# A change to a kernel

A Trainium2 kernel in raw Bass. Each change is traced through the code before it is run; then its result is given, and at the end why.

## The inputs

The reference program's inputs, by name, type and shape:

~~~text
x: float32 [16, 256, 256]
ctx_1024: float32 [16, 120, 256]
mask_Bx1xSxS2_ik1: int32 [16, 1, 256, 120]
L0_attn_pos_emb: float32 [2048, 256]
L0_attn_global_memory: float32 [1, 64, 256]
L0_attn_conv_w: float32 [256, 256, 4]
L0_attn_conv_b: float32 [256]
L0_attn_gate_w: float32 [512, 256]
L0_attn_gate_b: float32 [256]
L0_attn_out_w: float32 [256, 256]
L0_attn_out_b: float32 [256]
L0_xattn_Wq: float32 [256, 256]
L0_xattn_Wk: float32 [256, 256]
L0_xattn_Wv: float32 [256, 256]
L0_xattn_Wo: float32 [256, 256]
L0_ffn_router_w: float32 [8, 256]
L0_ffn_w1: float32 [8, 512, 256]
L0_ffn_w2: float32 [8, 256, 512]
L0_ffn_w3: float32 [8, 512, 256]
~~~

## The kernel

This version passes the check below. Parts that the changes do not touch are left out, as marked.

~~~python
from contextlib import ExitStack
import numpy as np
import concourse.bass as bass
from concourse import mybir
F32 = mybir.dt.float32
BF16 = mybir.dt.bfloat16
I32 = mybir.dt.int32
U32 = mybir.dt.uint32
ALU = mybir.AluOpType
ACT = mybir.ActivationFunctionType
AX_X = mybir.AxisListType.X
P = 128
D = 256
DT = D // P
H = 16
HD = D // H
HU = H // DT
NB = 16
S = 256
# ... lines 20 to 23 left out
KX = 120
E = 8
# ... lines 26 to 38 left out
Q_PARTS = (0, 0, 0, 1, 1, 2)
K_PARTS = (0, 1, 2, 0, 1, 0)
SLOTS = len(Q_PARTS)
KS = SLOTS * HD
KX_ROWS = KS + HU
class Memory:
    def __init__(self, nc, a, ctx):
# ... lines 46 to 48 left out
        self.neg_ident = self.sb("neg_ident", [P, P], BF16)
        self.eps = self.sb("eps", [P, 4])
        self.scores = [self.ps(f"ps_scores{i}", [P, HU, P]) for i in range(2)]
        self.turn = self.ps("ps_turn", [P, HU, P])
# ... lines 53 to 65 left out
        self.cross_in, self.q_made, self.q_read, self.q_stored, self.mask_in, self.zero_done = (
            self.sem(n) for n in ("cross_in", "q_made", "q_read", "q_stored", "mask_in", "zero_done"))
        self.q_stacked, self.k_stacked = ([self.sem(f"{n}{i}") for i in range(3)] for n in ("q_stacked", "k_stacked"))
# ... lines 69 to 71 left out
    def sb(self, name, shape, dt=F32, ctx=None):
        return (ctx or self.ctx).enter_context(self.nc.sbuf_tensor(name, shape, dt))
    def ps(self, name, shape):
        return self.ctx.enter_context(self.nc.psum_tensor(name, shape, F32))
    def sem(self, name):
        return self.ctx.enter_context(self.nc.semaphore(name))
# ... lines 78 to 87 left out
def self_attention(m, ctx):
    nc, a = m.nc, m.a
    sb = lambda n, s, dt=F32: m.sb(n, s, dt, ctx)
    sem = lambda n: m.sem("sa_" + n)
    UPR = 2 * DT * NT
    OPR = UPR // 2
    R = 2
    NP = NB // R
    GK = 3 * G
    pos = sb("pos", [P, NT, D])
    conv_w = m.taps
    conv_b = sb("conv_b", [P, D])
    gate_w = sb("gate_w", [P, 2 * DT, D])
    gate_b = sb("gate_b", [P, DT])
    out_w = sb("out_w", [P, DT, D])
    out_b = sb("out_b", [P, D])
    w = [sb(f"w{i}", [P, NT, D]) for i in range(4)]
    wT = sb("wT", [P, DT, R, S])
    wp = sb("wp", [P, 3, DT, R, S], BF16)
    rest = sb("rest", [P, DT, S])
    gn = sb("gn", [P, D])
# ... lines 109 to 111 left out
    qs, ks = ([first[:].rearrange("k (h r t) -> k h r t", h=H, r=R), sb(n, [k, H, R, S], BF16)[:]]
              for first, n, k in ((m.q_stack, "qs1", KX_ROWS), (m.k_stack, "ks1", KS)))
    gs = [sb(f"gs{i}", [KX_ROWS, H, GK], BF16) for i in range(2)]
    vl = [sb(f"vl{i}", [P, NT, H, 2 * HD]) for i in range(2)]
    vg = [sb(f"vg{i}", [P, H, 2 * HD]) for i in range(2)]
# ... lines 117 to 120 left out
    att = [[sb(f"att{n}{kind}", [P, D]) for kind in range(2)] for n in range(NT)]
    memory = att[1][1]
    attT = sb("attT", [P, 2 * DT, S])
    tanhT = sb("tanhT", [P, DT, S])
# ... lines 125 to 142 stand in the diff
        sem(n) for n in ("stepped", "mv_done", "rstd_done", "norm_done", "w_done"))
    wT_made, wT_read, w_first, w_split = (sem(n) for n in ("wT_made", "wT_read", "w_first", "w_split"))
    row0_stored, w_stored = sem("row0_stored"), sem("w_stored")
    row0_stacked, w_stacked, g_stacked = (
        [sem(f"{n}{i}") for i in range(3)] for n in ("row0_stacked", "w_stacked", "g_stacked"))
    vl_done, xb_done, vg_done = sem("vl_done"), sem("xb_done"), sem("vg_done")
    mem_made, mem_read, conv_made, conv_read, gT_made, gT_read = (
        sem(n) for n in ("mem_made", "mem_read", "conv_made", "conv_read", "gT_made", "gT_read"))
    g_first, g_split, g_stored = (sem(n) for n in ("g_first", "g_split", "g_stored"))
    scored, maxed, shifted, exped, valued, out_copied = (
        sem(n) for n in ("scored", "maxed", "shifted", "exped", "valued", "out_copied"))
    max_turned, max_copied = sem("max_turned"), sem("max_copied")
    back_made, back_read, att_made, att_read = (
        sem(n) for n in ("back_made", "back_read", "att_made", "att_read"))
    gate_made, diff_done, tanh_done, half_done, mixed, proj_made, proj_read = (
        sem(n) for n in ("gate_made", "diff_done", "tanh_done", "half_done", "mixed", "proj_made", "proj_read"))
    ctx_in = [sem("ctx_in0"), sem("ctx_in1")]
# ... lines 160 to 166 stand in the diff
    def global_unit(b, s):
        return UPR // 2 * b + s // 2
    def sync_program(sp):
        x_t = a["x"].rearrange("b (n p) d -> p (b n) d", p=P)
# ... lines 171 to 175 left out
        def stack(dst, scratch, parts, loaded, before, under_way, paced=True):
            for s, part in enumerate(parts):
                if paced and (s > 2 or under_way):
                    sp.wait_ge(loaded[s % 3], before + 16 * (s // 3))
                sp.dma_start(dst[s:KS:SLOTS], scratch[part].rearrange("(h d) t -> d h t", d=HD))\
                    .then_inc(loaded[s % 3], 16)
        def stack_first_pair(r, stored, stacked, paced):
            rows = w_scr[0][:, :, r * S:(r + 1) * S]
            sp.wait_ge(w_split, 3 * r + 3)
            sp.dma_start(rows.rearrange("c (k p) t -> p c k t", p=P), wp[:, :, :, r, :]).then_inc(stored, 16)
            sp.wait_ge(stored, 16)
            stack(qs[0][:, :, r, :], rows, Q_PARTS, stacked, 0, False, paced)
            if r > 0:
                stack(ks[0][:, :, r, :], rows, K_PARTS, stacked, 32, True, paced)
        def stack_w(p):
            i = p % 2
            sp.wait_ge(w_split, 3 * R * (p + 1))
# ... lines 193 to 197 left out
            if p > 1:
                sp.wait_ge(shifted, R * UPR * (p - 1))
            stack(qs[i].rearrange("k h r t -> k h (r t)"), w_scr[i], Q_PARTS, w_stacked, 64 * p, False)
            stack(ks[i].rearrange("k h r t -> k h (r t)"), w_scr[i], K_PARTS, w_stacked, 64 * p + 32, True)
        def stack_g(p):
            i = p % 2
            sp.wait_ge(g_split, 3 * p + 3)
            if p > 0:
                for loaded in g_stacked:
                    sp.wait_ge(loaded, 32 * p)
            sp.dma_start(g_scr[i].rearrange("c (k p) t -> p c k t", p=P), gp[:]).then_inc(g_stored, 16)
# ... lines 209 to 215 stand in the diff
            sp.dma_start(ctx_n[c % 2][:], a["ctx"][c]).then_inc(ctx_in[c % 2], 16)
        def store_keys_values(c):
            sp.wait_ge(k_split, 3 * c + 3)
            sp.dma_start(m.k_scr[:, :, c, :].rearrange("c (k p) t -> p c k t", p=P), kp[:]).then_inc(k_stored, 16)
# ... lines 220 to 229 left out
        def stack_cross_keys():
            sp.wait_ge(k_stored, 16 * R)
            sp.wait_ge(shifted, R * UPR * (NP - 1))
            for s, part in enumerate(K_PARTS):
                if s > 2:
                    sp.wait_ge(m.k_stacked[s % 3], 16)
                sp.dma_start(m.ks[0][s:KS:SLOTS].rearrange("k h r t -> k h (r t)"),
                             m.k_scr[part, :, 0:R, :].rearrange("(h d) r t -> d h (r t)", d=HD))\
                    .then_inc(m.k_stacked[s % 3], 16)
        def stack_cross_queries(r):
            sp.wait_ge(w_split, 3 * (NB + r) + 3)
            sp.dma_start(m.q_scr[r].rearrange("c (k p) t -> p c k t", p=P), wp[:, :, :, r, :]).then_inc(m.q_stored, 16)
            sp.wait_ge(m.q_stored, 16 * r + 16)
            stack(m.qs[r], m.q_scr[r], Q_PARTS, m.q_stacked, 32 * r, r > 0)
        sp.dma_start(m.xres[:, 0:NT, :], x_t[:, 0:NT, :]).then_inc(x_first, 16)
        sp.dma_start(pos[:], a["pos_emb"][0:S].rearrange("(n p) d -> p n d", p=P)).then_inc(first_in, 16)
        sp.dma_start(m.ident[:], a["ident"]).then_inc(first_in, 16)
# ... lines 247 to 263 stand in the diff
        for p in range(1, NP):
            if p < NP - 1:
                load_x(p + 1)
            stack_w(p)
# ... lines 268 to 284 left out
    def gpsimd_program(pool):
        def deviations(c):
# ... lines 287 to 292 left out
            pool.tensor_tensor(rstd[i][:], rstd[i][:], m.eps[:, 0:1].unsqueeze(1).broadcast_to((P, NT, 1)),
                               ALU.pow).then_inc(rstd_done, 1)
        def add_pos(c):
            pool.wait_ge(norm_done, NT * c + NT)
            pool.tensor_tensor(w[c % 4][:], w[c % 4][:], pos[:], ALU.add).then_inc(w_done, 1)
        def add_out_bias(c):
# ... lines 299 to 309 stand in the diff
            pool.wait_ge(w_split, 3 * c + 2)
            pool.tensor_tensor(wp[:, 2, :, r, :], rest[:], wp[:, 1, :, r, :], ALU.subtract).then_inc(w_split, 1)
        def values_of(c):
            i, g = c % 2, slice(0, G) if c % R == 0 else slice(G, P)
            pool.wait_ge(w_done, c + 1)
            if c > 1:
                pool.wait_ge(valued, UPR * (c - 1))
            pool.tensor_copy(vl[i][:, :, :, 0:HD], w[c % 4][:].rearrange("p n (h d) -> p n h d", d=HD))\
                .then_inc(vl_done, 1)
            pool.wait_ge(conv_read, c // R + 1)
            pool.wait_ge(vl_done, c + 1)
            pool.tensor_copy(vg[i][g, :, 0:HD], gn[g, :].rearrange("p (h d) -> p h d", d=HD)).then_inc(vg_done, 1)
            pool.wait_ge(vg_done, c + 1)
        def split_g(p):
            pool.wait_ge(g_first, p + 1)
            pool.tensor_tensor(grest[:], gT[:], gp[:, 0, :, :], ALU.subtract).then_inc(g_split, 1)
            pool.wait_ge(g_split, 3 * p + 1)
            pool.tensor_copy(gp[:, 1, :, :], grest[:]).then_inc(g_split, 1)
# ... lines 328 to 334 stand in the diff
            pool.wait_ge(k_split, 3 * c + 1)
            pool.tensor_copy(kp[:, 1, :, :], krest[:]).then_inc(k_split, 1)
            pool.wait_ge(k_split, 3 * c + 2)
            pool.tensor_tensor(kp[:, 2, :, :], krest[:], kp[:, 1, :, :], ALU.subtract).then_inc(k_split, 1)
# ... lines 339 to 351 left out
        pool.memset(rowmax[1][:], 0.0).then_inc(pool_set, 1)
# ... lines 353 to 355 left out
        pool.wait_ge(first_in, N_FIRST)
        split_w(1)
        pool.wait_ge(conv_in, N_CONV)
        pool.wait_ge(w_split, 6)
        pool.tensor_copy(vg[0][G:P, :, 0:HD], memory[G:P, :].rearrange("p (h d) -> p h d", d=HD)).then_inc(pool_set, 1)
        pool.wait_ge(pool_set, 9)
        pool.tensor_copy(vg[1][0:G, :, 0:HD], memory[0:G, :].rearrange("p (h d) -> p h d", d=HD)).then_inc(pool_set, 1)
        for i in range(2):
            pool.wait_ge(pool_set, 10 + i)
            pool.tensor_copy(gs[i][KS:, :, :].rearrange("j (f h) g -> j f h g", f=DT),
                             m.ident[KS:KX_ROWS, KS:KX_ROWS].unsqueeze(1).unsqueeze(3).broadcast_to((HU, DT, HU, GK)))\
                .then_inc(pool_set, 1)
# ... lines 368 to 375 stand in the diff
            add_out_bias(c)
        for b in range(NB + 1):
            ahead, nxt, even = b + 3 < NB, b // R + 1 < NP, b % R == 0
# ... lines 379 to 384 left out
            if b + 1 < NB:
                values_of(b + 1)
# ... lines 387 to 403 left out
    def tensor_program(pe):
# ... lines 405 to 434 left out
        def scores(b, s):
            n, kind, f = unit(s)
            p, r, U = b // R, b % R, UPR * b + s
            i = p % 2
            if s == 0 and b == 0:
                for loaded in row0_stacked:
# ... lines 441 to 446 left out
            for h in range(HU):
                mm = pe.matmul(m.scores[0][:, h, :], ks[i][:, f * HU + h, r, n * P:(n + 1) * P],
                               qs[i][0:KS, f * HU + h, r, n * P:(n + 1) * P], start=(h % 4 == 0), stop=False,
                               skip_group_check=True)
            mm.then_inc(scored, 1)
        def queries_scores(b, s):
            n, kind, f = unit(s)
            p, r, U = b // R, b % R, UPR * b + s
            i = p % 2
            if s == 1:
                for loaded in g_stacked:
                    pe.wait_ge(loaded, 32 * p + 32)
            if U > 1:
                pe.wait_ge(maxed, U - 1)
            for h in range(HU):
                mm = pe.matmul(m.turn[:, h, :], qs[i][0:KS, f * HU + h, r, n * P:(n + 1) * P],
                               gs[i][0:KS, f * HU + h, r * G:r * G + P], start=(h % 4 == 0), stop=(h % 4 == 3),
                               skip_group_check=True)
            mm.then_inc(scored, 1)
        def turn_max(b, s):
            U = UPR * b + s
            pe.wait_ge(maxed, U + 1)
            if U > 1:
# ... lines 470 to 477 stand in the diff
            i = p % 2
            pe.wait_ge(max_copied, global_unit(b, s) + 1)
            for h in range(HU):
                mm = pe.matmul(m.scores[1][:, h, :], gs[i][:, f * HU + h, r * G:r * G + P],
                               qs[i][:, f * HU + h, r, n * P:(n + 1) * P], start=(h % 4 == 0), stop=(h % 4 == 3),
                               skip_group_check=True)
            mm.then_inc(shifted, 1)
        def subtract_max(b, s):
            pe.wait_ge(maxed, UPR * b + s + 1)
            for h in range(HU):
                mm = pe.matmul(m.scores[0][:, h, :], rowmax[0][:, h:h + 1].broadcast_to((P, P)),
                               m.neg_ident[:], start=False, stop=(h % 4 == 3), skip_group_check=True)
            mm.then_inc(shifted, 1)
        def values(b, s):
            n, kind, f = unit(s)
            i, U = b % 2, UPR * b + s
            if s == 0:
                pe.wait_ge(vl_done, b + 1)
                pe.wait_ge(vg_done, b + 1)
            if U == 0:
                pe.wait_ge(k_read, 1)
                pe.wait_ge(v_read, 1)
            elif kind == 0:
                pe.wait_ge(out_copied, U // 2)
            pe.wait_ge(exped, U + 1)
            for h in range(HU):
                v = vg[i][:, f * HU + h, :] if kind else vl[i][:, n, f * HU + h, :]
                j = h % 4
                mm = pe.matmul(m.out[32 * j:32 * j + 32, 2 * kind + h // 4, :], v, probs[s % 2][:, h, :], start=True,
                               stop=True, tile_position=(0, 32 * j), skip_group_check=True)
            mm.then_inc(valued, 1)
        def turn_back(b, n, kind, bank):
            pe.wait_ge(out_copied, OPR * b + 2 * n + 2)
            for f in range(2):
                for g in range(2):
                    mm = pe.transpose(bank[:, (2 * f + g) * P:(2 * f + g + 1) * P], outT[2 * n + f][:, 2 * kind + g, :],
                                      m.ident[:])
            mm.then_inc(back_made, 1)
        def turn_att(b, n, bank):
            pe.wait_ge(back_read, OPR * b + 2 * n + 2)
            for kind in range(2):
                for k in range(DT):
                    c = (kind * DT + k) * P
# ... lines 521 to 526 stand in the diff
                    mm = pe.matmul(m.misc[:, o * S:(o + 1) * S], gate_w[:, c, o * P:(o + 1) * P], attT[:, c, :],
                                   start=(c == 0), stop=(c == 2 * DT - 1))
            mm.then_inc(gate_made, 1)
        def project(b):
            pe.wait_ge(mixed, b + 1)
            for n in range(NT):
                for k in range(DT):
                    mm = pe.matmul(m.misc[:, n * D:(n + 1) * D], mixT[:, k, n * P:(n + 1) * P], out_w[:, k, :],
                                   start=(k == 0), stop=(k == DT - 1))
            mm.then_inc(proj_made, 1)
        def turn_c(c, bank):
            pe.wait_ge(ctx_in[c % 2], 16 * (c // 2 + 1))
            for k in range(DT):
                mm = pe.transpose(bank[:, k * KX:(k + 1) * KX], ctx_n[c % 2][:, k * P:(k + 1) * P],
                                  m.ident[0:KX, 0:KX])
            mm.then_inc(cT_made, 1)
        def keys_values(c, bank):
            pe.wait_ge(cT_read, c + 1)
            for o in range(DT):
                for k in range(DT):
                    pe.matmul(bank[:, o * KX:(o + 1) * KX], wk[:, k, o * P:(o + 1) * P], cT[:, k, :],
                              start=(k == 0), stop=(k == DT - 1))
            for k in range(DT):
                mm = pe.matmul(bank[0:KX, DT * KX:DT * KX + D], cT[:, k, :], wv[:, k, :], start=(k == 0),
# ... lines 551 to 553 left out
        pe.wait_ge(first_in, N_FIRST)
        turn_w(0, m.misc)
        turn_w(1, side[1])
        pe.wait_ge(conv_in, N_CONV)
        for k in range(DT):
            mm = pe.transpose(side[0][:, k * G:(k + 1) * G], memory[0:G, k * P:(k + 1) * P], m.ident[0:G, 0:G])
# ... lines 560 to 563 left out
        pe.wait_ge(rest_in, N_REST)
        keys_values(0, whole_out)
        pe.wait_ge(dve_set, 1)
        scores(0, 0)
        for b in range(NB + 1):
            p = b // R
            some, more, old, even, nxt = b < NB, b < NB - 1, b > 0, b % R == 0, b // R + 1 < NP
            last = b // R == NP - 1
            if some:
                if old:
                    pe.wait_ge(att_read, NT * (b - 1) + 1)
                else:
                    pe.wait_ge(mem_read, 1)
                    pe.wait_ge(wT_read, 2)
                queries_scores(b, 1)
                subtract_max(b, 0)
            if more:
                if old:
                    pe.wait_ge(proj_read, b - 1)
                else:
                    pe.wait_ge(gT_read, 1)
                turn_c(b + 1, m.misc)
            if old:
                values(b - 1, UPR - 1)
# ... lines 588 to 593 stand in the diff
                    turn_w(b + 2, m.misc)
                else:
                    turn_g(p + 1)
            elif last:
                pe.wait_ge(proj_read, b - 1)
                cross_queries(1)
# ... lines 600 to 608 stand in the diff
                queries_scores(b, 3)
                subtract_max(b, 2)
            if old:
                if (nxt or last) and even:
# ... lines 613 to 619 left out
                turn_back(b - 1, 1, 1, m.misc)
            if some:
                values(b, 1)
            if some:
                scores(b, 4)
# ... lines 625 to 637 stand in the diff
                    pe.wait_ge(v_read, b + 2)
                if (nxt or last) and even:
                    pe.wait_ge(wT_read, b + 4)
                queries_scores(b, 5)
                subtract_max(b, 4)
            if old:
                gate(b - 1)
            if some:
                values(b, 3)
            if some:
                scores(b, 6)
                turn_max(b, 5)
                turn_back(b, 0, 0, side[0])
                values(b, 4)
                keys_scores(b, 5)
# ... lines 653 to 659 left out
            if some:
                pe.wait_ge(back_read, OPR * b + 1)
                queries_scores(b, 7)
                subtract_max(b, 6)
# ... lines 664 to 669 left out
                turn_back(b, 0, 1, m.misc)
                values(b, 5)
            if more:
                scores(b + 1, 0)
            if some:
                turn_max(b, 7)
                values(b, 6)
# ... lines 677 to 681 left out
    def scalar_program(act):
        def copy_wT(c, bank):
            act.wait_ge(wT_made, c + 1)
            if c > 1:
                act.wait_ge(w_split, 3 * (c - 2) + 1)
                act.wait_ge(conv_made, c // R)
            act.copy(wT[:, :, c % R, :], bank.rearrange("p (k t) -> p k t", k=DT)).then_inc(wT_read, 1)
        def first_w(c):
# ... lines 690 to 693 left out
            if p == 1:
                act.wait_ge(row0_stored, 16)
# ... lines 696 to 703 left out
        def copy_gT(p):
# ... lines 705 to 710 left out
            if p > 0:
                act.wait_ge(g_stored, 16 * p)
            act.copy(gp[:, 0, :, :], gT[:]).then_inc(g_first, 1)
        def copy_cT(c, bank):
# ... lines 715 to 717 left out
            act.copy(cT[:], bank[:, 0:DT * KX].rearrange("p (k t) -> p k t", k=DT)).then_inc(cT_read, 1)
        def copy_keys_values(c, bank):
            act.wait_ge(kv_made, c + 1)
            if c > 0:
                act.wait_ge(k_split, 3 * c)
            act.copy(kT[:], bank[:, 0:DT * KX].rearrange("p (k t) -> p k t", k=DT)).then_inc(k_read, 1)
            if c > 1:
# ... lines 725 to 730 stand in the diff
            act.copy(kp[:, 0, :, :], kT[:]).then_inc(k_first, 1)
        whole_out = m.out[:].rearrange("p a b -> p (a b)")
        def exponentials(b, s):
            U = UPR * b + s
            act.wait_ge(shifted, U + 1)
            if U > 1:
                act.wait_ge(valued, U - 1)
            act.activation(probs[s % 2][:], m.scores[s % 2][:], ACT.Exp, scale=SCALE).then_inc(exped, 1)
        def copy_max(b, s):
            n, kind, f = unit(s)
            act.wait_ge(max_turned, global_unit(b, s) + 1)
            act.copy(qs[b // R % 2][KS:, f * HU:(f + 1) * HU, b % R, n * P:(n + 1) * P],
                     m.scores[1][KS:KX_ROWS, 0:1, :].broadcast_to((HU, HU, P))).then_inc(max_copied, 1)
        def copy_out(b, s):
            n, kind, f = unit(s)
            act.wait_ge(valued, UPR * b + s + 1)
# ... lines 747 to 754 left out
        def squash(b):
            act.wait_ge(gate_made, b + 1)
            if b > 0:
                act.wait_ge(half_done, b)
            for o in range(DT):
                act.activation(tanhT[:, o, :], m.misc[:, o * S:(o + 1) * S], ACT.Tanh, bias=gate_b[:, o:o + 1],
                               scale=0.5).then_inc(tanh_done, 1)
# ... lines 762 to 771 stand in the diff
        first_w(1)
        act.wait_ge(mem_made, 1)
        act.copy(gT[:, :, G:2 * G], side[0][:, 0:DT * G].rearrange("p (k g) -> p k g", k=DT)).then_inc(mem_read, 1)
        act.wait_ge(mem_read, 1)
        act.wait_ge(row0_stored, 16)
        for s, part in enumerate(K_PARTS):
            act.dma_start(ks[0][s:KS:SLOTS, :, 0, :], w_scr[0][part, :, 0:S].rearrange("(h d) t -> d h t", d=HD))\
                .then_inc(row0_stacked[s % 3], 16)
        copy_cT(0, whole_out)
# ... lines 781 to 792 stand in the diff
                copy_out(b - 1, 7)
            if some:
                copy_max(b, 1)
            if nxt and even:
# ... lines 797 to 805 left out
            if some:
                exponentials(b, 1)
            if some:
                exponentials(b, 2)
                copy_out(b, 1)
            if some:
# ... lines 812 to 823 stand in the diff
                first_w(b + 3)
            if old:
                squash(b - 1)
            if some:
                copy_out(b, 3)
            if some:
                copy_max(b, 5)
                exponentials(b, 5)
# ... lines 832 to 834 left out
            if some:
                exponentials(b, 6)
                copy_out(b, 5)
            if some:
                copy_max(b, 7)
                copy_attT(b, 0, side[0])
                exponentials(b, 7)
    def vector_program(dve):
        steps = 0
        def step(ins):
            nonlocal steps
# ... lines 846 to 848 left out
        def normalise(c):
            i = c % 2
            if c == 0:
                dve.wait_ge(x_first, 16)
            elif c < NB:
                dve.wait_ge(x_in[c // R % 2], 16 * (c // R // 2 + 1))
            else:
                dve.wait_ge(proj_read, c - NB + 1)
            for n in range(NT):
                ins = dve.bn_stats(stats[i][:, n, :], m.xres[:, NT * (c % NB) + n, :])
            step(ins)
            for n in range(NT):
                dve.bn_aggr(mv[i][:, n, :], stats[i][:, n, :]).then_inc(mv_done, 1)
        def apply_norm(c):
            dve.wait_ge(rstd_done, 2 * c + 2)
            if c > 3:
                dve.wait_ge(wT_made, c - 3)
                dve.wait_ge(vl_done, c - 3)
            for n in range(NT):
                dve.tensor_scalar(w[c % 4][:, n, :], m.xres[:, NT * (c % NB) + n, :], mv[c % 2][:, n, 0:1],
                                  rstd[c % 2][:, n, :], ALU.subtract, ALU.mult).then_inc(norm_done, 1)
        def add_conv_bias(p):
# ... lines 871 to 874 left out
            dve.tensor_tensor(gn[:], m.misc[:, 0:D], conv_b[:], ALU.add).then_inc(conv_read, 1)
        def maxima(b, s):
            n, kind, f = unit(s)
            U = UPR * b + s
# ... lines 879 to 885 stand in the diff
            sums = bank.rearrange("p (h d) -> p h d", h=H)
            dve.wait_ge(back_made, o + 1)
            if o > 1:
                dve.wait_ge(back_read, o - 1)
            step(dve.reciprocal(rec[kind][:], sums[:, :, HD:HD + 1]))
            if b > 0:
                dve.wait_ge(att_made, NT * (b - 1) + n + 1)
            dve.tensor_tensor(att[n][kind][:].rearrange("p (h d) -> p h d", d=HD), sums[:, :, 0:HD],
                              rec[kind][:].broadcast_to((P, H, HD)), ALU.mult).then_inc(back_read, 1)
# ... lines 895 to 908 left out
        for c in range(2):
            normalise(c)
        for c in range(2):
            apply_norm(c)
            dve.wait_ge(norm_done, NT * c + NT)
            dve.wait_ge(first_in, N_FIRST)
            dve.tensor_tensor(w[c][:], w[c][:], pos[:], ALU.add).then_inc(w_done, 1)
        dve.wait_ge(w_first, 1)
        dve.tensor_tensor(rest[:], wT[:, :, 0, :], wp[:, 0, :, 0, :], ALU.subtract).then_inc(w_split, 1)
        dve.wait_ge(w_split, 1)
        dve.tensor_copy(wp[:, 1, :, 0, :], rest[:]).then_inc(w_split, 1)
# ... lines 920 to 926 stand in the diff
        dve.tensor_tensor(grest[:], gT[:], gp[:, 0, :, :], ALU.subtract).then_inc(g_split, 1)
        dve.wait_ge(g_split, 1)
        dve.tensor_copy(gp[:, 1, :, :], grest[:]).then_inc(g_split, 1)
# ... lines 930 to 941 stand in the diff
                maxima(b, 2)
            if old:
                divide(b - 1, 1, 0, side[1])
            if ahead:
                apply_norm(b + 3)
            if some:
# ... lines 948 to 950 left out
            if some:
                maxima(b, 4)
            if some:
                maxima(b, 5)
            if some:
                maxima(b, 6)
                divide(b, 0, 0, side[0])
# ... lines 958 to 961 left out
            if some:
# ... lines 963 to 974 left out
def cross_and_experts(m, ctx):
    nc, a = m.nc, m.a
    sb = lambda n, s, dt=F32: m.sb(n, s, dt, ctx)
    sem = lambda n: m.sem("xa_" + n)
    UPR = DT * NT
# ... lines 980 to 988 left out
    rest = sb("xrest", [P, DT, S])
# ... lines 990 to 998 left out
    rowmax = [sb(f"xa_rowmax{i}", [P, HU], BF16) for i in range(2)]
# ... lines 1000 to 1004 left out
    before, ones = sb("before", [P, P], BF16), sb("ones", [P, P], BF16)
# ... lines 1006 to 1024 left out
        sb(n, [P, E]) for n in ("room", "tiles_e", "taken", "behind", "skipped"))
# ... lines 1026 to 1063 left out
    pool_set = sem("pool_set")
    stepped, mv_done, rstd_done, norm_done = (sem(n) for n in ("stepped", "mv_done", "rstd_done", "norm_done"))
    nT_made, nT_read, q_first, q_split = (sem(n) for n in ("nT_made", "nT_read", "q_first", "q_split"))
    v_in = [sem(f"v_in{i}") for i in range(3)]
    scored, masked, maxed, shifted, exped, turned, valued, out_copied = (
        sem(n) for n in ("scored", "masked", "maxed", "shifted", "exped", "turned", "valued", "out_copied"))
    turn_read = sem("turn_read")
    back_made, back_read, att_made, att_read, proj_made, proj_read = (
        sem(n) for n in ("back_made", "back_read", "att_made", "att_read", "proj_made", "proj_read"))
    bmv_done, brstd_done, b_done = (sem(n) for n in ("bmv_done", "brstd_done", "b_done"))
    bT_made, bT_read, logits_made, logits_read = (
        sem(n) for n in ("bT_made", "bT_read", "logits_made", "logits_read"))
    x_stored, b_stored = ([sem(f"{n}{i}") for i in range(2)] for n in ("x_stored", "b_stored"))
    spares_stored = sem("spares_stored")
    tables_set, chosen, counted, counts_read, slotted = (
        sem(n) for n in ("tables_set", "chosen", "counted", "counts_read", "slotted"))
    BATCHES = NB // R
    T = R * NT
    route_in, dispatched, listed, records_in, records_turned, records_read = (
        sem(n) for n in ("route_in", "dispatched", "listed", "records_in", "records_turned", "records_read"))
    within_done, lanes_counted, far_done, slots_done = (
        sem(n) for n in ("within_done", "lanes_counted", "far_done", "slots_done"))
    w2_in = sem("w2_in")
    w13_in, tile_in = ([sem(f"{n}{i}") for i in range(k)] for n, k in (("w13_in", 3), ("tile_in", 4)))
    x_turned, xT_read, h_made, silu_done, gate_done, y_made, y_scaled, y_added = (
        sem(n) for n in ("x_turned", "xT_read", "h_made", "silu_done", "gate_done", "y_made", "y_scaled", "y_added"))
    def sync_program(sp):
# ... lines 1091 to 1131 left out
        def stack(dst, parts, part_rows, loaded, before, half):
            for i in range(3):
                if half:
                    sp.wait_ge(loaded[i], before + 16)
                s = 3 * half + i
                sp.dma_start(dst[s:KS:SLOTS], part_rows(parts[s])).then_inc(loaded[i], 16)
# ... lines 1138 to 1142 left out
        def stack_q(b, half):
            i = b % 2
            if half == 0:
                sp.wait_ge(q_stored, 16 * b + 16)
                sp.wait_ge(scored, UPR * (b - 1))
            stack(qs[i], Q_PARTS, lambda part: q_scr[i][part].rearrange("(h d) t -> d h t", d=HD), q_stacked, 32 * b, half)
        def stack_k(p, half):
            if half == 0:
                for loaded in k_stacked:
                    sp.wait_ge(loaded, 32 * p)
                if p > 1:
                    sp.wait_ge(scored, R * UPR * (p - 1))
            rows = lambda part: m.k_scr[part, :, R * p:R * p + R, :].rearrange("(h d) r t -> d h (r t)", d=HD)
            stack(ks[p % 2].rearrange("k h r t -> k h (r t)"), K_PARTS, rows, k_stacked, 32 * p, half)
        def load_v(b):
            if b > 2:
                sp.wait_ge(valued, UPR * (b - 2))
# ... lines 1160 to 1202 left out
    def gpsimd_program(pool):
# ... lines 1204 to 1228 left out
        def set_tables():
# ... lines 1230 to 1234 left out
            for j in range(TOP):
                pool.tensor_copy(entry[:, :, j, 0:1], token1[:].unsqueeze(2)).then_inc(tables_set, 1)
# ... lines 1237 to 1282 left out
        def make_zero(b):
            pool.wait_ge(mask_in, 16 * b + 16)
            pool.wait_ge(masked, UPR * (b - 1))
            pool.tensor_scalar(zero[b % 2], mask[b % 2], 0.0, None, ALU.is_equal).then_inc(zero_done, 1)
        def split_row(b):
# ... lines 1288 to 1291 left out
            pool.tensor_tensor(rest[:], qT[:], qp[:, 0, :, :], ALU.subtract).then_inc(q_split, 1)
            pool.wait_ge(q_split, 3 * c + 1)
            pool.tensor_copy(qp[:, 1, :, :], rest[:]).then_inc(q_split, 1)
            pool.wait_ge(q_split, 3 * c + 2)
            pool.tensor_tensor(qp[:, 2, :, :], rest[:], qp[:, 1, :, :], ALU.subtract).then_inc(q_split, 1)
# ... lines 1297 to 1342 left out
    def tensor_program(pe):
# ... lines 1344 to 1359 left out
        def scores(b, s):
# ... lines 1361 to 1373 left out
        def subtract_max(b, s):
            pe.wait_ge(maxed, UPR * b + s + 1)
            for g in range(2):
                mm = pe.matmul(m.scores[s % 2][:, 4 * g:4 * g + 4, 0:KX], m.neg_ident[:],
                               rowmax[s % 2][:, 4 * g:4 * g + 4].unsqueeze(2).broadcast_to((P, 4, KX)),
                               start=False, stop=True, skip_group_check=True)
            mm.then_inc(shifted, 1)
        def turn(b, s):
# ... lines 1382 to 1390 left out
        def values(b, s):
            f, U = s % DT, UPR * b + s
            if s == 0:
                pe.wait_ge(v_in[b % 3], 16 * (b // 3) + 16)
            pe.wait_ge(turn_read, U + 1)
            if f == 0 and U > 0:
                pe.wait_ge(out_copied, U // 2)
            for h in range(HU):
                j = h % 4
                mm = pe.matmul(m.out[32 * j:32 * j + 32, 2 * f + h // 4, :], vx[b % 3][:, f * HU + h, :],
                               probsT[s % 2][0:KX, h, :], start=True, stop=True, tile_position=(0, 32 * j),
                               skip_group_check=True)
            mm.then_inc(valued, 1)
        def turn_back(b, n):
            pe.wait_ge(out_copied, NT * b + n + 1)
            for g in range(4):
                mm = pe.transpose(m.misc[:, g * P:(g + 1) * P], outT[n][:, g, :], m.ident[:])
            mm.then_inc(back_made, 1)
# ... lines 1409 to 1418 left out
        def turn_row(r):
            pe.wait_ge(b_done, NT * r + NT)
            pe.wait_ge(turn_read, min(UPR * (r + 2) + 1, UPR * NB))
# ... lines 1422 to 1427 left out
        def logits(r):
# ... lines 1429 to 1433 left out
            if r < NB - 2:
                pe.wait_ge(exped, UPR * (r + 2) + 3)
                place = m.scores[0][:, 0:NT, KX:KX + E]
            else:
                pe.wait_ge(proj_read, NT * NB)
                pe.wait_ge(counts_read, BATCHES - 1)
                place = late_logits[r % 2]
# ... lines 1441 to 1445 left out
        def count(k):
# ... lines 1447 to 1451 left out
            if k < BATCHES - 2:
                pe.wait_ge(exped, UPR * (R * k + 4) + 3)
# ... lines 1454 to 1461 left out
            for t in range(T):
                mm = pe.matmul(space(0, 1), ones[:], sel[:, t:t + 1, :], start=(t == 0), stop=(t == T - 1),
                               skip_group_check=True)
# ... lines 1465 to 1477 left out
        def count_within():
            pe.wait_ge(within_done, 1)
            for e in range(E):
                mm = pe.matmul(within_ps[:, e:e + 1], within[e], ones[:, 0:1], start=True, stop=True,
                               skip_group_check=True)
            mm.then_inc(lanes_counted, 1)
        def turn_x(r):
            if r == 0:
                pe.wait_ge(turn_read, UPR * NB)
# ... lines 1487 to 1492 left out
        def hidden(r):
            pe.wait_ge(xT_read, r + 1)
            pe.wait_ge(w13_in[r % 3], 32 * (r // 3) + 32)
            if r < 2:
                pe.wait_ge(exped, UPR * NB)
# ... lines 1498 to 1637 left out
    def scalar_program(act):
        def apply_norm(b):
            c = b - R
            act.wait_ge(rstd_done, 4 * c + 4)
            if c > 0:
                act.wait_ge(nT_made, c)
            for n in range(NT):
                act.activation(xn[:, n, :], m.xres[:, NT * b + n, :], ACT.Identity, bias=shift[:, n, :],
                               scale=rstd[:, n, :]).then_inc(norm_done, 1)
# ... lines 1647 to 1666 left out
        def exponentials(b, s):
            U = UPR * b + s
            act.wait_ge(shifted, U + 1)
            if U > 1:
                act.wait_ge(turned, U - 1)
            act.activation(probs[s % 2][:, :, 0:KX], m.scores[s % 2][:, :, 0:KX], ACT.Exp, scale=SCALE)\
                .then_inc(exped, 1)
        def evacuate(b, s):
# ... lines 1675 to 1678 left out
            act.copy(probsT[s % 2][0:KX, :, :], m.turn[0:KX, :, :]).then_inc(turn_read, 1)
# ... lines 1680 to 1686 left out
        def copy_attT(b, n):
            act.wait_ge(att_made, NT * b + n + 1)
            act.copy(attT[:], m.misc[:, 0:D].rearrange("p (k t) -> p k t", k=DT)).then_inc(att_read, 1)
# ... lines 1690 to 1762 left out
    def vector_program(dve):
# ... lines 1764 to 1769 left out
        def normalise(b):
            c = b - R
            if c > 0:
                dve.wait_ge(norm_done, NT * c)
            for n in range(NT):
                ins = dve.bn_stats(stats[:, n, :], m.xres[:, NT * b + n, :])
            step(ins)
            for n in range(NT):
                dve.bn_aggr(mv[:, n, :], stats[:, n, :]).then_inc(mv_done, 1)
        def copy_logits(r):
            place = m.scores[0][:, 0:NT, KX:KX + E] if r < NB - 2 else late_logits[r % 2]
            dve.wait_ge(logits_made, r + 1)
            dve.tensor_copy(logit[:, NT * r:NT * r + NT, :], place).then_inc(logits_read, 1)
        def copy_counts(k):
            place = m.scores[0][:, 3:4 + T, KX:KX + E] if k < BATCHES - 2 else late_counts
# ... lines 1785 to 1787 left out
            dve.tensor_copy(counts[:], place).then_inc(counts_read, 1)
# ... lines 1789 to 1809 left out
        def place(k):
# ... lines 1811 to 1918 left out
        def maxima(b, s):
# ... lines 1920 to 1928 left out
            dve.copy_predicated(sc, zero[b % 2][:, n, :].unsqueeze(1).broadcast_to((P, HU, KX)),
                                masked_score[:].unsqueeze(2).broadcast_to((P, HU, KX))).then_inc(masked, 1)
            dve.wait_ge(masked, U + 1)
            dve.tensor_reduce(rowmax[s % 2][:], sc, AX_X, ALU.max).then_inc(maxed, 1)
        def divide(b, n):
# ... lines 1934 to 1939 left out
            dve.tensor_tensor(att[:].rearrange("p (h d) -> p h d", d=HD), sums[:, :, 0:HD],
                              rec[:].broadcast_to((P, H, HD)), ALU.mult).then_inc(back_read, 1)
        def residual(b, n):
# ... lines 1943 to 1945 left out
            dve.tensor_tensor(x, m.misc[:, 0:D], x, ALU.add).then_inc(proj_read, 1)
# ... lines 1947 to 2059 left out
~~~

## The check

Each version is built for the chip and then run in the instruction-level simulator with its race detector on. The run must end, and the outputs must be finite and agree with the reference within bounds. A version can fail by a data race, a semaphore race, a deadlock, NaN or inf, wrong values, a read of memory that it has not written, or a refusal by the build. The simulator fills memory that was never written with NaN and refuses most reads of bytes that still belong to an earlier tile.

## Change 1, to the kernel above

~~~diff
--- before.py
+++ after.py
@@ -125,18 +125,19 @@
     diffT = sb("diffT", [P, DT, S])
     mixT = diffT
     probs = [sb(f"sa_probs{i}", [P, HU, P]) for i in range(2)]
-    rowmax = [sb(f"sa_rowmax{i}", [P, n], BF16) for i, n in enumerate((HU, 32))]
+    rowmax = [sb(f"sa_rowmax{i}", [P, n], BF16) for i, n in enumerate((HU, KX_ROWS))]
     outT = [sb(f"sa_outT{i}", [P, 4, P]) for i in range(4)]
     wk, wv = (sb(n + "_sb", [P, DT, D]) for n in ("WkT", "WvT"))
     ctx_n = [sb(f"ctx_n{i}", [KX, D]) for i in range(2)]
     cT = sb("cT", [P, DT, KX])
     kT = sb("kT", [P, DT, KX])
     kp = sb("kp", [P, 3, DT, KX], BF16)
-    krest = sb("krest", [P, DT, KX])
+    krest = rest[:, :, 0:KX]
     vx = [sb(f"sa_vx{i}", [KX, H, 2 * HD]) for i in range(2)]
     w_scr = [nc.dram_tensor(f"w_scr{i}", [3, D, R * S], BF16, kind="Internal").ap() for i in range(2)]
     g_scr = [nc.dram_tensor(f"g_scr{i}", [3, D, GK], BF16, kind="Internal").ap() for i in range(2)]
-    x_first, first_in, conv_in, rest_in = sem("x_first"), sem("first_in"), sem("conv_in"), sem("rest_in")
+    x_first, first_in, conv_in, rest_in, late_in = (
+        sem(n) for n in ("x_first", "first_in", "conv_in", "rest_in", "late_in"))
     x_in = [sem("x_in0"), sem("x_in1")]
     pool_set, dve_set, bias_set, warm = sem("pool_set"), sem("dve_set"), sem("bias_set"), sem("warm")
     stepped, mv_done, rstd_done, norm_done, w_done = (
@@ -160,7 +161,7 @@
     cT_made, cT_read, kv_made, k_read, k_first, v_read, k_split, k_stored = (
         sem(n) for n in ("cT_made", "cT_read", "kv_made", "k_read", "k_first", "v_read", "k_split", "k_stored"))
     v_stored = [sem("v_stored0"), sem("v_stored1")]
-    N_FIRST, N_CONV, N_REST = 2 * 16, 4 * 16, 7 * 16
+    N_FIRST, N_CONV, N_REST, N_LATE_IN = 2 * 16, 4 * 16, 5 * 16, 2 * 16
     side = [m.half[i].rearrange("p a b -> p (a b)") for i in range(2)]
     def unit(s):
         return s // 4, s % 2, s // 2 % 2
@@ -209,7 +210,10 @@
             sp.wait_ge(g_stored, 16 * p + 16)
             if p > 1:
                 sp.wait_ge(shifted, R * UPR * (p - 1))
-            stack(gs[i][:], g_scr[i], K_PARTS, g_stacked, 32 * p, False)
+            if p > 0:
+                stack(gs[i], g_scr[i], K_PARTS, g_stacked, 32 * p, False)
+            else:
+                stack(gs[i], g_scr[i], K_PARTS[0:3], g_stacked, 0, False)
         def load_ctx(c):
             if c > 1:
                 sp.wait_ge(cT_made, c - 1)
@@ -247,17 +251,17 @@
         sp.dma_start(m.xres[:, NT:2 * NT, :], x_t[:, NT:2 * NT, :]).then_inc(x_in[0], 16)
         sp.wait_ge(x_in[0], 16)
         load_ctx(0)
+        for k in range(DT):
+            sp.dma_start(gate_b[:, k:k + 1], a["gate_b"][k * P:(k + 1) * P].unsqueeze(1)).then_inc(rest_in, 16)
+        sp.dma_start(out_b[:], a["out_b"].unsqueeze(0).broadcast_to((P, D))).then_inc(rest_in, 16)
         sp.dma_start(wk[:], a["WkT"].rearrange("(k p) o -> p k o", p=P)).then_inc(rest_in, 16)
         sp.dma_start(wv[:], a["WvT"].rearrange("(k p) o -> p k o", p=P)).then_inc(rest_in, 16)
+        stack_first_pair(0, row0_stored, row0_stacked, False)
         load_x(1)
         load_ctx(1)
-        for k in range(DT):
-            sp.dma_start(gate_b[:, k:k + 1], a["gate_b"][k * P:(k + 1) * P].unsqueeze(1)).then_inc(rest_in, 16)
-        sp.dma_start(gate_w[:], a["gate_w"].rearrange("(k p) o -> p k o", p=P)).then_inc(rest_in, 16)
-        sp.dma_start(out_w[:], a["out_w"].rearrange("(k p) o -> p k o", p=P)).then_inc(rest_in, 16)
-        sp.dma_start(out_b[:], a["out_b"].unsqueeze(0).broadcast_to((P, D))).then_inc(rest_in, 16)
-        stack_first_pair(0, row0_stored, row0_stacked, False)
         stack_g(0)
+        sp.dma_start(gate_w[:], a["gate_w"].rearrange("(k p) o -> p k o", p=P)).then_inc(late_in, 16)
+        sp.dma_start(out_w[:], a["out_w"].rearrange("(k p) o -> p k o", p=P)).then_inc(late_in, 16)
         stack_first_pair(1, w_stored, w_stacked, True)
         store_keys_values(0)
         load_ctx(2)
@@ -299,11 +303,16 @@
             x = m.xres[:, NT * c:NT * c + NT, :]
             pool.wait_ge(norm_done, NT * c + NT)
             pool.tensor_tensor(x, x, out_b[:].unsqueeze(1).broadcast_to((P, NT, D)), ALU.add).then_inc(xb_done, 1)
+        rows_split = keys_split = 0
         def split_w(c):
             r = c % R
             pool.wait_ge(w_first, c + 1)
+            nonlocal rows_split
+            if keys_split > 0:
+                pool.wait_ge(k_split, 3 * keys_split)
             if c > 0:
                 pool.wait_ge(w_split, 3 * c)
+            rows_split = c + 1
             pool.tensor_tensor(rest[:], wT[:, :, r, :], wp[:, 0, :, r, :], ALU.subtract).then_inc(w_split, 1)
             pool.wait_ge(w_split, 3 * c + 1)
             pool.tensor_copy(wp[:, 1, :, r, :], rest[:]).then_inc(w_split, 1)
@@ -328,7 +337,10 @@
             pool.wait_ge(g_split, 3 * p + 2)
             pool.tensor_tensor(gp[:, 2, :, :], grest[:], gp[:, 1, :, :], ALU.subtract).then_inc(g_split, 1)
         def split_k(c):
+            nonlocal keys_split
             pool.wait_ge(k_first, c + 1)
+            pool.wait_ge(w_split, 3 * rows_split)
+            keys_split = c + 1
             if c > 0:
                 pool.wait_ge(k_split, 3 * c)
             pool.tensor_tensor(krest[:], kT[:], kp[:, 0, :, :], ALU.subtract).then_inc(k_split, 1)
@@ -368,8 +380,8 @@
         pool.wait_ge(pool_set, 12)
         pool.wait_ge(rest_in, N_REST)
         pool.tensor_scalar(gate_b[:], gate_b[:], 0.5, None, ALU.mult).then_inc(bias_set, 1)
+        values_of(0)
         deviations(2)
-        values_of(0)
         split_k(0)
         add_pos(2)
         for c in range(3):
@@ -470,8 +482,8 @@
                 pe.wait_ge(exped, U - 1)
             else:
                 pe.wait_ge(pool_set, 12)
-            pe.matmul(m.scores[1][KS:, 0, :], rowmax[1][:], m.neg_ident[:], start=True, stop=True,
-                      tile_position=(0, KS), skip_group_check=True).then_inc(max_turned, 1)
+            pe.matmul(m.scores[1][0:KX_ROWS, 0, :], rowmax[1][:], m.neg_ident[:], start=True, stop=True,
+                      skip_group_check=True).then_inc(max_turned, 1)
         def keys_scores(b, s):
             n, kind, f = unit(s)
             p, r = b // R, b % R
@@ -521,6 +533,8 @@
                     mm = pe.transpose(bank[:, c:c + P], att[n][kind][:, k * P:(k + 1) * P], m.ident[:])
             mm.then_inc(att_made, 1)
         def gate(b):
+            if b == 0:
+                pe.wait_ge(late_in, N_LATE_IN)
             pe.wait_ge(att_read, NT * b + NT)
             for o in range(DT):
                 for c in range(2 * DT):
@@ -588,6 +602,10 @@
             if some:
                 scores(b, 2)
                 turn_max(b, 1)
+            if old:
+                if not some:
+                    pe.wait_ge(maxed, UPR * b)
+                turn_back(b - 1, 1, 0, side[1])
             if nxt or last and even:
                 pe.wait_ge(cT_read, b + 2)
                 if even:
@@ -600,9 +618,6 @@
             if some:
                 values(b, 0)
                 keys_scores(b, 1)
-                pe.wait_ge(maxed, UPR * b + 2)
-            if old:
-                turn_back(b - 1, 1, 0, side[1])
             if some:
                 if old:
                     pe.wait_ge(back_read, OPR * (b - 1) + 3)
@@ -625,13 +640,13 @@
                 turn_max(b, 3)
             if old:
                 turn_att(b - 1, 1, m.misc)
-            if some:
-                values(b, 2)
-                keys_scores(b, 3)
             if (nxt or last) and even:
                 turn_w(b + 3, side[1])
             if more:
                 keys_values(b + 1, side[0])
+            if some:
+                values(b, 2)
+                keys_scores(b, 3)
             if some:
                 if more:
                     pe.wait_ge(k_read, b + 2)
@@ -725,6 +740,7 @@
                 act.wait_ge(v_stored[c % 2], 16 * (c // 2))
             act.copy(vx[c % 2][:, :, 0:HD], bank[0:KX, DT * KX:DT * KX + D].rearrange("p (h d) -> p h d", d=HD))\
                 .then_inc(v_read, 1)
+        def first_k(c):
             act.wait_ge(k_read, c + 1)
             if c > 0:
                 act.wait_ge(k_stored, 16 * c)
@@ -762,10 +778,10 @@
         act.wait_ge(pool_set, 1)
         act.activation(m.eps[:, 1:2], m.eps[:, 0:1], ACT.Exp).then_inc(warm, 1)
         act.wait_ge(x_first, 16)
-        act.dma_start(conv_w[:], a["conv_w"].rearrange("(k p) t o -> p k t o", p=P)).then_inc(conv_in, 16)
         act.dma_start(conv_b[:], a["conv_b"].unsqueeze(0).broadcast_to((P, D))).then_inc(conv_in, 16)
         act.dma_start(memory[0:G, :], a["global_memory"][0]).then_inc(conv_in, 16)
         act.dma_start(memory[G:P, :], a["global_memory"][0]).then_inc(conv_in, 16)
+        act.dma_start(conv_w[:], a["conv_w"].rearrange("(k p) t o -> p k t o", p=P)).then_inc(conv_in, 16)
         copy_wT(0, m.misc[:])
         first_w(0)
         copy_wT(1, side[1])
@@ -781,12 +797,18 @@
         copy_gT(0)
         act.wait_ge(pool_set, 8)
         copy_keys_values(0, whole_out)
+        first_k(0)
         act.wait_ge(bias_set, 1)
         for b in range(NB + 1):
             some, old, even, nxt = b < NB, b > 0, b % R == 0, b // R + 1 < NP
             last = b // R == NP - 1
             if some:
                 exponentials(b, 0)
+            if b == 0:
+                act.wait_ge(g_stored, 16)
+                for s in range(3, SLOTS):
+                    act.dma_start(gs[0][s:KS:SLOTS], g_scr[0][K_PARTS[s]].rearrange("(h d) t -> d h t", d=HD))\
+                        .then_inc(g_stacked[s % 3], 16)
             if b + 1 < NB:
                 copy_cT(b + 1, m.misc)
             if old:
@@ -812,12 +834,14 @@
                 copy_max(b, 3)
             if old:
                 copy_attT(b - 1, 1, m.misc[:])
-            if some:
-                exponentials(b, 3)
             if (nxt or last) and even:
                 copy_wT(b + 3, side[1])
             if b + 1 < NB:
                 copy_keys_values(b + 1, side[0])
+            if some:
+                exponentials(b, 3)
+            if b + 1 < NB:
+                first_k(b + 1)
             if some:
                 exponentials(b, 4)
             if nxt and even:
@@ -879,7 +903,8 @@
             dve.wait_ge(scored, U + 1)
             if U > 1:
                 dve.wait_ge(shifted, U - 1)
-            dve.tensor_reduce(rowmax[kind][:, 0:HU], m.turn[:] if kind else m.scores[0][:], AX_X, ALU.max)\
+            place = rowmax[1][:, KS:KX_ROWS] if kind else rowmax[0][:]
+            dve.tensor_reduce(place, m.turn[:] if kind else m.scores[0][:], AX_X, ALU.max)\
                 .then_inc(maxed, 1)
         def divide(b, n, kind, bank):
             o = OPR * b + 2 * n + kind
@@ -920,7 +945,6 @@
         dve.wait_ge(w_split, 2)
         dve.tensor_tensor(wp[:, 2, :, 0, :], rest[:], wp[:, 1, :, 0, :], ALU.subtract).then_inc(w_split, 1)
         dve.tensor_scalar(m.neg_ident[:], m.ident[:], -1.0, None, ALU.mult).then_inc(dve_set, 1)
-        normalise(2)
         dve.wait_ge(conv_in, N_CONV)
         add_conv_bias(0)
         dve.wait_ge(g_first, 1)
@@ -930,12 +954,14 @@
         dve.wait_ge(g_split, 2)
         dve.tensor_tensor(gp[:, 2, :, :], grest[:], gp[:, 1, :, :], ALU.subtract).then_inc(g_split, 1)
         maxima(0, 0)
-        apply_norm(2)
+        normalise(2)
         for b in range(NB + 1):
             some, more, old, even = b < NB, b < NB - 1, b > 0, b % R == 0
             ahead, nxt = b + 3 < NB + R, b // R + 1 < NP
             if some:
                 maxima(b, 1)
+            if b == 0:
+                apply_norm(2)
             if ahead:
                 normalise(b + 3)
             if some:
~~~

### Trace

1. Hunks in diff order.
 - `rowmax[1]` widens from [P, 32] to [P, KX_ROWS] bf16. `krest` becomes a view of `rest`. `late_in` is added.
 - `N_REST` goes from 7*16 to 5*16, and `N_LATE_IN` is 2*16.
 - `stack_g(0)` stacks only `K_PARTS[0:3]` into `gs[0]`.
 - SP start-up loads are reordered. `gate_w` and `out_w` move to `late_in`.
 - `split_w` and `split_k` get cross waits for the shared `rest`.
 - Pool runs `values_of(0)` before `deviations(2)`.
 - `turn_max` writes rows 0:104 of `m.scores[1]` without a tile position.
 - `gate(0)` waits on `late_in`.
 - PE moves `turn_back(b - 1, 1, 0, side[1])`, `values(b, 2)` and `keys_scores(b, 3)`.
 - ACT splits off `first_k`, reorders `conv_w`, issues the other three `gs[0]` DMAs inside the loop, and moves `exponentials(b, 3)`.
 - DVE writes the maxima to columns 96:104 and moves `normalise(2)` and `apply_norm(2)`.

2. `rowmax[1]`. KS = 6*16 = 96, HU = 8, KX_ROWS = 104. Are columns 0:96 ever unwritten when the matmul reads them? `pool.memset(rowmax[1][:], 0.0)` covers the whole tensor, and the first `turn_max` has `pe.wait_ge(pool_set, 12)` in its else branch. The maxima go to `rowmax[1][:, KS:KX_ROWS]`, so output row 96+h is minus the maximum of head h, which is what `copy_max` reads from `m.scores[1][KS:KX_ROWS, 0:1, :]`. Overwriting rows 0:96 is guarded by `pe.wait_ge(exped, U - 1)`, and `keys_scores` later starts its own groups after `max_copied`. Closed.

3. `krest` inside `rest`. Can the two splits overlap? DVE makes row 0, bringing `w_split` to 3. `split_w(1)` waits 3 and ends at 6 with `rows_split = 2`. `split_k(0)` then has `pool.wait_ge(w_split, 3 * rows_split)`, which is 6. The next `split_w` has `pool.wait_ge(k_split, 3 * keys_split)`, which is 3. Both directions are held. The `nonlocal` lines precede the use of each assigned name. Closed.

4. Counts of the loads. Before the ctx and stack work, `rest_in` gets 2 from `gate_b`, 1 from `out_b`, 1 from `wk` and 1 from `wv`: 5*16 = 80 = `N_REST`. `late_in` gets `gate_w` and `out_w`: 32. `gate_w` is read first by `gate(0)`, which waits 32, and `project(0)` follows it on PE through `mixed`. Closed.

5. `stack_g(0)`. SP runs `stack(gs[i], g_scr[i], K_PARTS[0:3], g_stacked, 0, False)`. With s = 0, 1, 2, each of `g_stacked[0..2]` gets 16 and no pacing wait occurs. ACT issues s = 3, 4, 5 with `.then_inc(g_stacked[s % 3], 16)`, taking each to 32. Does sharing a semaphore between two queues matter? The Trainium skill's DMA page warns that an intermediate value does not identify which DMA landed. The waits on these are `32 * p + 32` in `queries_scores` and `32 * p` in `stack_g(p)`, so for pair 0 the full 32 is demanded. Rows `s:KS:SLOTS` are disjoint. The source is ready because ACT waits `g_stored` 16, and the second store of `g_scr` waits for 32. The count is sound if the ACT DMAs are issued at all.

6. Where does ACT issue them? At b = 0 the ACT text is:
 - `if some: exponentials(b, 0)`
 - then `if b == 0: act.wait_ge(g_stored, 16)` and the three DMAs.
 `exponentials(0, 0)` begins with `act.wait_ge(shifted, U + 1)`, with U = 0, so it needs `shifted >= 1`. The three DMAs stand behind that wait on the same instruction stream.

7. Who raises `shifted` to 1? The printed increments are in `keys_scores` and `subtract_max`, both on PE. PE calls `scores(0, 0)` before its loop, and that increments only `scored`. In the loop at b = 0, after `mem_read` 1 and `wT_read` 2, PE runs `queries_scores(b, 1)` and only then `subtract_max(b, 0)`.

8. What does `queries_scores(0, 1)` need? Its s == 1 branch has p = 0:
 - `for loaded in g_stacked:`
 - `pe.wait_ge(loaded, 32 * p + 32)`
 So all three semaphores must reach 32. SP has supplied 16 each. The missing 16 each come from ACT's three DMAs.
 The chain is: PE waits for `g_stacked` 32; ACT must issue its DMAs; ACT is held at `shifted >= 1`; `shifted` comes from `subtract_max(0, 0)`, which is behind PE's wait. That is a closed cycle.

9. Can anything else break the cycle? Could SP add the missing 16? Its next `g_stacked` additions are in `stack_g(1)`, which first does `for loaded in g_stacked: sp.wait_ge(loaded, 32 * p)` with p = 1, again 32. It also needs `g_split` 6, from later loop work. Could the wait in `exponentials` be passed by another engine's increment? The printed code increments self-attention's `shifted` only in the two PE functions. Some start-up lines on PE and ACT are left out, but the diff does not touch them, and before the change SP alone brought all three to 32, so an unseen extra 16 has no place in the printed counts. The old order was free of this cycle: all six gs DMAs were on SP, which does not wait on `shifted` for p < 2.

10. Is an earlier failure possible on the way to that point? SP's `stack_first_pair(0)` waits `w_split` 3, supplied by DVE after `w_first` 1. `load_x(1)` coming later is not needed for rows 0 and 1. `conv_w` issued last on ACT still adds to the same `conv_in` total of 64. DVE reaches `maxima(0, 0)` after `add_conv_bias(0)` and the g split; `normalise(2)` follows and increments `mv_done` for Pool. `values_of(0)` before `deviations(2)` needs only `w_done` 1 and `conv_read` 1. `first_k(0)` follows `copy_keys_values(0)` directly. No race or refusal shows here.

11. Remaining moves, briefly. The `turn_back(b - 1, 1, 0)` move drops `maxed >= UPR*b + 2`, but `turn_max(b, 1)` just before it has `pe.wait_ge(maxed, U + 1)`, the same value; at b = NB the added `maxed` wait stands in. On PE, `turn_w(b + 3)` and `keys_values(b + 1)` now precede `values(b, 2)`, and ACT moves `exponentials(b, 3)` behind the matching copies, so the two orders agree. `first_k` keeps its `k_read` and `k_stored` waits.

12. Weighing. The widened matmul and the shared `rest` hold. The split of the gs stacking puts three required DMAs behind an exponential whose operand is finished by PE only after those DMAs land. This is met at b = 0, s = 1, on every schedule, before any main-loop product. The forecast is that PE, ACT and then the other engines stop for ever.

Verdict before the run: it deadlocks (chance of passing: 3 in 100).

### Result

The version deadlocked.

~~~text
DeadlockException: Deadlock detected!
simulate(): machine quiescent with 17 timeline(s) still parked — deadlock:
  core 0 I-116: parked on SemWait { wait: SyncWait { sync_type: semaphore, id: 131, ant_name: Some("sa_w_split"), wait_mode: sem_ge_imm, wait_value: Some(12), wait_reg: None }, receive_overhead_ns: 0 }
  core 0 I-1261: parked on SemWait { wait: SyncWait { sync_type: semaphore, id: 140, ant_name: Some("sa_g_stacked0"), wait_mode: sem_ge_imm, wait_value: Some(32), wait_reg: None }, receive_overhead_ns: 12 }
  core 0 I-627: parked on SemWait { wait: SyncWait { sync_type: semaphore, id: 126, ant_name: Some("sa_norm_done"), wait_mode: sem_ge_imm, wait_value: Some(6), wait_reg: None }, receive_overhead_ns: 35 }
  core 0 I-6330: parked on SemWait { wait: SyncWait { sync_type: semaphore, id: 157, ant_name: Some("sa_shifted"), wait_mode: sem_ge_imm, wait_value: Some(1), wait_reg: None }, receive_overhead_ns: 8 }
  core 0 I-7563: parked on SemWait { wait: SyncWait { sync_type: semaphore, id: 155, ant_name: Some("sa_scored"), wait_mode: sem_ge_imm, wait_value: Some(2), wait_reg: None }, receive_overhead_ns: 7 }
[cut]
~~~

## Trying a fix

Steps 6 to 8 found it: PE's I-1261 needs `sa_g_stacked0` at 32, while ACT's I-6330 holds the missing 16 behind `sa_shifted` 1. The other printed waits follow; the message is cut. The repair issues ACT's DMAs before `exponentials(b, 0)`, keeping the split across queues.

~~~diff
--- before.py
+++ after.py
@@ -803,6 +803,4 @@
             some, old, even, nxt = b < NB, b > 0, b % R == 0, b // R + 1 < NP
             last = b // R == NP - 1
-            if some:
-                exponentials(b, 0)
             if b == 0:
                 act.wait_ge(g_stored, 16)
@@ -810,4 +808,6 @@
                     act.dma_start(gs[0][s:KS:SLOTS], g_scr[0][K_PARTS[s]].rearrange("(h d) t -> d h t", d=HD))\
                         .then_inc(g_stacked[s % 3], 16)
+            if some:
+                exponentials(b, 0)
             if b + 1 < NB:
                 copy_cT(b + 1, m.misc)
~~~

ACT now waits only for `g_stored` 16. SP's store needs `g_split` 3, which DVE makes after `copy_gT(0)`, already passed by ACT, and before `maxima(0, 0)`. Each `g_stacked` semaphore then reaches 32 without `shifted`. Counts and space are unchanged. The risk is a second fault in the moved PE, ACT or DVE work, or in an order that rests on a left-out line; the printed orders agree, so passing is likely. Chance of passing: 83 in 100.

The patched version passed the check.

The run confirms that issuing ACT's three DMAs before `exponentials(b, 0)` cures the deadlock; it was not run on a chip. The split over two queues stays. The first exponential gives nothing up: its `shifted` 1 already stood behind PE's wait for `g_stacked` 32, and so behind `g_stored` 16. By the printed waits, moving `subtract_max(0, 0)` ahead of `queries_scores(0, 1)` on PE would also break the cycle. No run tested the change's other hunks alone.

## Why change 1 failed

A wait is satisfiable only if its producer does not itself stand behind that wait. Before the change SP issued all six stacking DMAs of pair 0, without waiting for `shifted`, and that protected these lines.

The code's waits decide the case. A chip would hang too, since the Trainium skill's page on debugging hangs names unsatisfiable semaphore waits as a cause; not run on a chip.

The trace in hindsight. The forecast was right, and steps 6 to 8 decided it.

Step 10 has one false detail: "`values_of(0)` before `deviations(2)` needs only `w_done` 1 and `conv_read` 1". The function also waits for `vl_done` 1 and `vg_done` 1, both raised by its own copies, so the cycle is unaffected. Step 4 puts the `rest_in` loads before the ctx work, but `load_ctx(0)` is issued ahead of them; the counts still hold. Step 5 lists the waits on `g_stacked` without the pacing waits inside `stack`, which for p > 0 ask for `32 * p + 16`; pair 0 has none.

Step 9 rested partly on left-out start-up lines when it excluded another source of the missing 16. The result settles that doubt. Step 10 also passed over the left-out body of `load_x`. The trace named no second fault, and the patched version showed none.

To carry over. When a change moves DMAs to another engine's stream, list every wait ahead of their new place and follow each producer. If that producer sits behind the wait for those same DMAs, the streams deadlock.
